# A change to a kernel

A Trainium2 kernel in raw Bass for eight cores. Each change is traced through the code before it is run; then its result is given, and at the end why.

## The inputs

The reference program's inputs, by name, type and shape, before any split over the cores:

~~~text
L0_attn_x: float32 [8, 4096, 1024]
L0_attn_conv_weight: float32 [1024, 1, 4]
L0_attn_conv_bias: float32 [1024]
L0_attn_Wr_w: float32 [1024, 1024]
L0_attn_Wr_b: float32 [1024]
L0_attn_Wi_w: float32 [1024, 1024]
L0_attn_Wi_b: float32 [1024]
L0_attn_log_a: float32 [1024]
L0_attn_out_w: float32 [1024, 1024]
L0_attn_norm_w: float32 [1024]
L0_ffn_W_r: float32 [1024, 1024]
L0_ffn_W_k: float32 [1024, 1024]
L0_ffn_W_v: float32 [1024, 1024]
L0_ffn_mu_r: float32 [1024]
L0_ffn_mu_k: float32 [1024]
~~~

## The kernel

This version passes the check below. Parts that the changes do not touch are left out, as marked.

~~~python
import numpy as np
from contextlib import ExitStack
import concourse.bass as bass
import concourse.mybir as mybir
from concourse.bass_utils import run_bass_kernel_spmd
F32 = mybir.dt.float32
BF16 = mybir.dt.bfloat16
AF = mybir.ActivationFunctionType
ALU = mybir.AluOpType
D = 1024
TOK = 4096
CH = 512
NCH = TOK // CH
KC = D // 128
SUB = CH // 128
LAST = NCH - 1
G = 64
R = 128 // G
NSET = KC // R
HALO = 16
LN_EPS = 1e-5
WARM = 64
RMS_EPS = 1e-6
LOG_CLIP = float(np.log(np.float32(1e-7)))
WNAMES = ("wr", "wi", "ow", "fr", "fk", "fv")
V_LOGA, V_WRB, V_WIB, V_CB, V_MUR, V_MUK, V_TAP = 0, 8, 16, 24, 32, 40, 48
NV = 80
SEMS = (
    "vecs", "nwl",
    "lx0", "lx1", "lx2", "lx3",
    "sto",
    "lQ0", "lQ1", "lQ2", "lQ3",
    "sty0", "sty1", "sty2", "sty3",
    "w_wr0", "w_wr1", "w_wi0", "w_wi1", "w_ow", "w_fr", "w_fk", "w_fva", "w_fvb",
    "g_set", "v_set", "a_set",
    "pt1", "pc", "pr", "pi", "po", "pk", "pf", "pv",
    "ev1", "sgr", "sgi", "xc", "es", "eg", "sqrt", "hb", "oe", "sqo", "sqq",
    "sx", "rl", "sgf", "sv", "n4",
    "bn", "bna", "ln1", "cl", "us", "dl", "uc", "t", "mn", "u", "hs", "hc", "q",
    "x2", "n3", "dd", "xkm", "xk", "xrm", "xr", "fh", "ka", "v", "y",
    "gst", "rs1", "hl1", "kq", "rs3", "rs4",
) + tuple("lX%d%d" % (b, s) for b in range(3) for s in range(4)) + (
    "tr10", "tr11", "tr12", "tr13", "tr30", "tr31", "tr32", "tr33")
def build_nc():
    nc = bass.Bass("TRN2", target_bir_lowering=False)
    x_h = nc.dram_tensor("x", [TOK, D], F32, kind="ExternalInput")
    y_h = nc.dram_tensor("y", [TOK, D], F32, kind="ExternalOutput")
    w_h = {n: nc.dram_tensor(n, [D, D], F32, kind="ExternalInput") for n in WNAMES}
    vecs_h = nc.dram_tensor("vecs", [128, NV], F32, kind="ExternalInput")
    normw_h = nc.dram_tensor("normw", [D], F32, kind="ExternalInput")
    with ExitStack() as st:
        def sb(name, shape, dt):
            return st.enter_context(nc.sbuf_tensor(name, shape, dt))
        S = {n: st.enter_context(nc.semaphore(n)) for n in SEMS}
        w_a = sb("w_a", [128, KC, D], BF16)
        w_b = sb("w_b", [128, KC, D], BF16)
        w_c = sb("w_c", [128, KC, D], BF16)
        wsb = {"wr": w_a, "wi": w_b, "ow": w_c, "fk": w_a, "fr": w_b}
        ident = sb("ident", [128, 128], BF16)
        identg = sb("identg", [128, G], BF16)
# ... lines 61 to 70 left out
        NT = TOK // 128
# ... lines 72 to 91 left out
        gb = sb("gb", [128, KC, CH], F32)
        ob = sb("ob", [128, SUB, D], F32)
        qt = [sb("qt%d" % i, [128, D], F32) for i in range(SUB)]
        ln1 = sb("ln1", [128, SUB, D], BF16)
        ln1F = sb("ln1F", [128, KC, HALO + CH], BF16)
        xc = sb("xc", [128, KC, CH], BF16)
        r16 = sb("r16", [128, KC, CH], BF16)
        tb = sb("tb", [128, KC, CH], BF16)
        dq = sb("dq", [128, KC, CH], BF16)
        hb = sb("hb", [128, KC, CH], BF16)
        ubt = bass.AP(ub, 0, [[KC * (CH + 1), 128], [D, SUB], [1, D]])
        gbt = bass.AP(gb, 0, [[KC * CH, 128], [D, SUB], [1, D]])
        X = [xin[:, :, :], ubt, gbt]
        vout = ob
        n3 = ln1
        dF = bass.AP(ln1, 0, [[SUB * D, 128], [CH, KC], [1, CH]])
        fF = ln1F
        xk, ka = xc, dq
        xr_of = (r16, hb)
        rf = bass.AP(w_c, 0, [[KC * D, 128], [1, KC * D]]).bitcast(F32)
        fva = bass.AP(diag, 0, [[32 * 128, 128], [D, 4], [1, D]])
        fvb = bass.AP(tb, 0, [[KC * CH, 128], [D, 4], [1, D]])
        PS = st.enter_context(nc.psum_tensor("PS", [128, 8 * 512], F32))
        def bank(b):
            return PS[:, b * 512:(b + 1) * 512]
        def tbank(s):
            return PS[:, s * 512:(s + 1) * 512].bitcast(BF16)
        def pair(b):
            return PS[:, b * 512:(b + 2) * 512]
        def rows(h, c, s=None):
            if s is None:
                return h[c * CH:(c + 1) * CH, :].rearrange("(s p) d -> p s d", p=128)
            return h[c * CH + s * 128:c * CH + (s + 1) * 128, :]
        def col(base, m):
            return vecs[:, base + m:base + m + 1]
        class Once:
            def __init__(self, eng):
                self.eng, self.passed = eng, {}
            def wait_ge(self, name, n):
                if n > self.passed.get(name, 0):
                    self.eng.wait_ge(S[name], n)
                    self.passed[name] = n
        def sync_program(sp):
            on = Once(sp)
            def load_x(c, s):
                sp.dma_start(xin[:, s, :], rows(x_h, c, s)).then_inc(S["lx%d" % s], 16)
            def store_o(c):
                on.wait_ge("oe", SUB * (c + 1))
                sp.dma_start(rows(y_h, c), ob[:, :, :]).then_inc(S["sto"], 16)
            def transpose_t1(c):
                for s in range(SUB):
                    on.wait_ge("ln1", SUB * c + s + 1)
                    on.wait_ge("pc", 8 * c)
                    on.wait_ge("hl1", c)
                    sp.dma_start_transpose(ln1F[:, :, HALO + s * 128:HALO + (s + 1) * 128], ln1[:, s, :]
                                           ).then_inc(S["tr1%d" % s], 16)
            def transpose_t3(c):
                for s in range(SUB):
                    on.wait_ge("n3", SUB * c + s + 1)
                    if c >= 1:
                        on.wait_ge("fh", c)
                    else:
                        on.wait_ge("hl1", NCH)
                    sp.dma_start_transpose(fF[:, :, HALO + s * 128:HALO + (s + 1) * 128], n3[:, s, :]
                                           ).then_inc(S["tr3%d" % s], 16)
            def load_q(c):
                for s in range(SUB):
                    if c >= 1:
                        on.wait_ge("x2", SUB * (c - 1) + s + 1)
                    on.wait_ge("sto", 16 * (c + 1))
                    sp.dma_start(qt[s][:, :], rows(y_h, c, s)).then_inc(S["lQ%d" % s], 16)
            def load_X(c, s):
                sp.dma_start(X[c % 3][:, s, :], rows(x_h, c, s)).then_inc(S["lX%d%d" % (c % 3, s)], 16)
            sp.dma_start(vecs[:, :], vecs_h[:, :]).then_inc(S["vecs"], 16)
            for s in range(SUB):
                load_x(0, s)
            for s in range(SUB):
                on.wait_ge("ln1", s + 1)
                load_x(1, s)
            sp.dma_start(nw[:, :], bass.AP(normw_h, 0, [[0, 128], [1, D]])).then_inc(S["nwl"], 16)
            for c in range(NCH):
                if c < LAST:
                    transpose_t1(c + 1)
                else:
                    transpose_t3(0)
                if c == 0:
                    for s in range(SUB):
                        load_x(2, s)
                if c + 3 < NCH:
                    for s in range(SUB):
                        on.wait_ge("ln1", SUB * (c + 2) + s + 1)
                        load_x(c + 3, s)
                if c == 2:
                    load_q(0)
                if c == 5:
                    for s in range(SUB):
                        on.wait_ge("ln1", SUB * LAST + s + 1)
                        load_X(0, s)
                if c == 6:
                    load_q(1)
                if c >= 1:
                    store_o(c - 1)
            on.wait_ge("sqrt", 2 * NCH)
            for s in range(SUB):
                load_X(1, s)
            on.wait_ge("hb", 2 * NCH)
            for s in range(SUB):
                load_X(2, s)
            load_q(2)
            transpose_t3(1)
            store_o(LAST)
            load_q(3)
            for c in range(1, NCH + 1):
                if c < LAST:
                    transpose_t3(c + 1)
                for s in range(SUB):
                    on.wait_ge("y", SUB * (c - 1) + s + 1)
                    sp.dma_start(rows(y_h, c - 1, s), vout[:, s, :]).then_inc(S["sty%d" % s], 16)
                    if c + 2 < NCH:
                        load_X(c + 2, s)
# ... lines 212 to 215 left out
        def gpsimd_program(g):
            on = Once(g)
            step = [0]
            def tt(out, a, b, op):
                if step[0]:
                    on.wait_ge("gst", step[0])
                step[0] += 1
                g.tensor_tensor(out, a, b, op).then_inc(S["gst"], 1)
            def end(out, a, b, op, sem):
                on.wait_ge("gst", step[0])
                g.tensor_tensor(out, a, b, op).then_inc(S[sem], 1)
            def ts(out, a, mul, add):
                if step[0]:
                    on.wait_ge("gst", step[0])
                step[0] += 1
                g.tensor_scalar(out, a, mul, add, ALU.mult, ALU.add).then_inc(S["gst"], 1)
            def ln1_rstd(c, pair):
                on.wait_ge("bna", SUB * c + 2 * pair + 2)
                i = SUB * c + 2 * pair
                ts(tmp[:, 0, i:i + 2], mv[:, i:i + 2, 1], 1.0, LN_EPS)
                end(rs1[:, i:i + 2], tmp[:, 0, i:i + 2], mhalf[:, 0:2], ALU.pow, "rs1")
            def halo(c):
                on.wait_ge("pc", 8 * c)
                g.tensor_copy(ln1F[:, :, HALO - 3:HALO], ln1F[:, :, HALO + CH - 3:HALO + CH]).then_inc(S["hl1"], 1)
            def q_scale(c):
# ... lines 241 to 248 left out
                tt(tmp[:, 6, i:n], tmp[:, 5, i:n], tmp[:, 4, i:n], ALU.subtract)
                tt(tmp[:, 7, i:n], tmp[:, 6, i:n], tmp[:, 1, i:n], ALU.add)
                tt(kk_[:, i:n], tmp[:, 7, i:n], mhalf[:, 0:SUB], ALU.pow)
                end(kmq[:, i:n], kk_[:, i:n], tmp[:, 3, i:n], ALU.mult, "kq")
            def ln3_rstd(c):
                i, n = SUB * c, SUB * (c + 1)
                on.wait_ge("x2", SUB * (c + 1))
                on.wait_ge("sx", SUB * (c + 1))
                ts(tmp[:, 0, i:n], sx1[:, i:n], -1.0 / D, 0.0)
                tt(tmp[:, 1, i:n], tmp[:, 0, i:n], tmp[:, 0, i:n], ALU.mult)
                ts(tmp[:, 2, i:n], sx2[:, i:n], 1.0 / D, LN_EPS)
                tt(tmp[:, 3, i:n], tmp[:, 2, i:n], tmp[:, 1, i:n], ALU.subtract)
                tt(rs3[:, i:n], tmp[:, 3, i:n], mhalf[:, 0:SUB], ALU.pow)
                end(nb3[:, i:n], tmp[:, 0, i:n], rs3[:, i:n], ALU.mult, "rs3")
            def ln4_rstd(c, s):
# ... lines 264 to 266 left out
                on.wait_ge("sv", SUB * c + s + 1)
                tt(tmp[:, 0, i:n], va[:, i:n, 0], va[:, i:n, 1], ALU.add)
                ts(tmp[:, 1, i:n], tmp[:, 0, i:n], -1.0 / D, 0.0)
                tt(tmp[:, 2, i:n], tmp[:, 1, i:n], tmp[:, 1, i:n], ALU.mult)
                ts(tmp[:, 3, i:n], vq[:, i:n], 1.0 / D, LN_EPS)
                tt(tmp[:, 4, i:n], tmp[:, 3, i:n], tmp[:, 2, i:n], ALU.subtract)
                tt(rs4[:, i:n], tmp[:, 4, i:n], mhalf[:, 0:1], ALU.pow)
                tt(tmp[:, 5, i:n], tmp[:, 1, i:n], rs4[:, i:n], ALU.mult)
                end(nb4[:, i:n], tmp[:, 5, i:n], kmq[:, i:n], ALU.subtract, "rs4")
            def weight(name, sem, lo=0, hi=D):
                g.dma_start(wsb[name][:, :, lo:hi],
                            w_h[name][:, lo:hi].rearrange("(k p) d -> p k d", p=128)
                            ).then_inc(S[sem], 16)
            def weight_fv(dst, k, sem):
                g.dma_start(dst, w_h["fv"][k * 128:(k + 4) * 128, :].rearrange("(k p) d -> p k d", p=128)
                            ).then_inc(S[sem], 16)
            g.iota(ob[:, 0, 0:128], [[1, 128]], channel_multiplier=-1,
                   allow_small_or_imprecise_dtypes=True).then_inc(S["g_set"], 1)
            for i, v in enumerate(constvals):
                g.memset(cdb[:, i:i + 1], float(v))
            g.memset(mhalf[:, :], -0.5)
            g.memset(ln1F[:, :, HALO - 3:HALO], 0.0)
            g.memset(ub[:, :, 0:1], 0.0)
            g.memset(hcar[:, :], 0.0).then_inc(S["g_set"], 1)
            on.wait_ge("lx1", 16)
            weight("wr", "w_wr0", 0, 512)
            on.wait_ge("g_set", 2)
            ln1_rstd(0, 0)
            weight("wr", "w_wr1", 512, D)
            ln1_rstd(0, 1)
            weight("wi", "w_wi0", 0, 512)
            weight("wi", "w_wi1", 512, D)
            for c in range(NCH):
                if c == 0:
                    ln1_rstd(1, 0)
                    ln1_rstd(1, 1)
                if c + 1 < NCH:
                    halo(c + 1)
                if c == 0:
                    on.wait_ge("tr13", 16)
                    weight("ow", "w_ow")
                if c + 2 < NCH:
                    ln1_rstd(c + 2, 0)
                    ln1_rstd(c + 2, 1)
                if c == LAST - 1:
                    q_scale(0)
                    ln3_rstd(0)
                if c == LAST:
                    on.wait_ge("pc", 8 * NCH)
                    g.memset(fF[:, :, HALO - 1:HALO], 0.0).then_inc(S["hl1"], 1)
                    on.wait_ge("pr", 8 * NCH)
                    weight("fk", "w_fk")
                    weight_fv(fva, 0, "w_fva")
                    on.wait_ge("pi", 8 * NCH)
                    weight("fr", "w_fr")
                    q_scale(1)
                    on.wait_ge("hs", 8 * NCH)
                    weight_fv(fvb, 4, "w_fvb")
            ln3_rstd(1)
            for c in range(NCH):
                if c >= 1:
                    ln4_rstd(c - 1, 2)
                    ln4_rstd(c - 1, 3)
                if c + 2 < NCH:
                    q_scale(c + 2)
                ln4_rstd(c, 0)
                ln4_rstd(c, 1)
                if c + 2 < NCH:
                    ln3_rstd(c + 2)
            ln4_rstd(LAST, 2)
            ln4_rstd(LAST, 3)
        def tensor_program(pe):
            on = Once(pe)
            def gate(c, name, sem, m):
                for k in range(KC):
                    mm = pe.matmul(bank(m), wsb[name][:, k, m * 128:(m + 1) * 128], xc[:, k, :],
                                   start=(k == 0), stop=(k == KC - 1))
                mm.then_inc(S[sem], 1)
            def conv(p, lo, n, last):
                for tap in range(4):
                    at = HALO - 3 + tap + lo
                    for j in range(R):
                        for i in range(R):
                            m = R * p + j
                            mm = pe.matmul(PS[G * j:G * j + G, (R * p + i) * 512 + lo:(R * p + i) * 512 + lo + n],
                                           diag[G * i:G * i + G, m * 4 + tap, 0:G],
                                           ln1F[G * i:G * i + G, m, at:at + n],
                                           start=(tap == 0), stop=(tap == 3))
                            if last and tap == 3 and j == R - 1:
                                mm.then_inc(S["pc"], 1)
            def transposed(name, c):
                for s in range(SUB):
                    on.wait_ge("%s%d" % (name, s), 16 * c)
            def token_group(act, rhs, sem, j):
                s, half = j // 2, j % 2
                for k in range(KC):
                    mm = pe.matmul(bank(j), act[:, k, s * 128:(s + 1) * 128],
                                   rhs(k)[:, half * 512:(half + 1) * 512],
                                   start=(k == 0), stop=(k == KC - 1))
                mm.then_inc(S[sem], 1)
            def ow(k):
                return w_c[:, k, :]
            def fr(k):
                return w_b[:, k, :]
            def fv(k):
                return fva[:, k, :] if k < 4 else fvb[:, k - 4, :]
            on.wait_ge("v_set", 1)
            for _ in range(WARM):
                pe.matmul(bank(5)[:, 0:128], ident[:, :], ident[:, :], start=True, stop=True)
            def transpose_first(s):
                on.wait_ge("ln1", s + 1)
                if s >= 2:
                    on.wait_ge("ev1", s - 1)
                for j in range(KC):
                    mm = pe.transpose(tbank(6 + s % 2)[:, j * 128:(j + 1) * 128],
                                      ln1[:, s, j * 128:(j + 1) * 128], ident[:, :])
                mm.then_inc(S["pt1"], 1)
            transpose_first(0)
            transpose_first(1)
            on.wait_ge("a_set", 1 + 22)
            on.wait_ge("v_set", 12)
            on.wait_ge("ev1", 2)
            for p in range(NSET - 1):
                conv(p, 0, 256, False)
            transpose_first(2)
            transpose_first(3)
            on.wait_ge("ev1", 4)
            for p in range(NSET - 1):
                conv(p, 256, 256, True)
            conv(NSET - 1, 0, 256, False)
            conv(NSET - 1, 256, 256, True)
            for c in range(NCH):
                on.wait_ge("xc", 8 * (c + 1))
                for m in range(KC):
                    on.wait_ge("w_wr%d" % (m // 4), 16)
                    if c >= 2:
                        on.wait_ge("oe", SUB * (c - 2) + m // 2 + 1)
                    gate(c, "wr", "pr", m)
                for m in range(KC):
                    on.wait_ge("w_wi%d" % (m // 4), 16)
                    on.wait_ge("sgr", 8 * c + m + 1)
                    gate(c, "wi", "pi", m)
                if c < LAST:
                    transposed("tr1", c + 1)
                    for p in range(NSET):
                        on.wait_ge("sgi", 8 * c + R * (p + 1))
                        conv(p, 0, CH, True)
                if c >= 1:
                    on.wait_ge("w_ow", 16)
                    on.wait_ge("hb", 2 * c)
                    for j in range(8):
                        if c < LAST:
                            on.wait_ge("xc", 8 * (c + 1) + j + 1)
                        else:
                            on.wait_ge("sgi", 8 * c + j + 1)
                        token_group(hb, ow, "po", j)
            for c in range(NCH):
                on.wait_ge("w_fk", 16)
                on.wait_ge("xk", c + 1)
                for m in range(KC):
                    if c == 0:
                        on.wait_ge("oe", SUB * (LAST - 1) + m // 2 + 1)
                    else:
                        on.wait_ge("v", 8 * (c - 1) + m + 1)
                    for k in range(KC):
                        mm = pe.matmul(bank(m), wsb["fk"][:, k, m * 128:(m + 1) * 128], xk[:, k, :],
                                       start=(k == 0), stop=(k == KC - 1))
                    mm.then_inc(S["pk"], 1)
                if c == 0:
                    on.wait_ge("hb", 2 * NCH)
                    for j in range(8):
                        on.wait_ge("rl", j // 2 + 1)
                        token_group(hb, ow, "po", j)
                on.wait_ge("w_fr", 16)
                on.wait_ge("xr", c + 1)
                for j in range(8):
                    if c == 0:
                        on.wait_ge("oe", SUB * LAST + j // 2 + 1)
                    else:
                        on.wait_ge("rl", 4 * c + j // 2 + 1)
                    token_group(xr_of[c % 2], fr, "pf", j)
                on.wait_ge("w_fva", 16)
                on.wait_ge("w_fvb", 16)
                on.wait_ge("ka", 2 * (c + 1))
                for j in range(8):
                    on.wait_ge("sgf", 4 * c + j // 2 + 1)
                    token_group(ka, fv, "pv", j)
        def scalar_program(a):
            on = Once(a)
            junk_of = {"n": 0, 0: None, 1: None}
            def square(src, acc, sem, n):
                i = junk_of["n"] % 2
                if junk_of[i]:
                    on.wait_ge(*junk_of[i])
                junk_of[i] = (sem, n)
                junk_of["n"] += 1
                a.activation(junk[i][:, 0:src.free_size()], src, AF.Square, bias=0.0, scale=1.0,
                             accum_out=acc).then_inc(S[sem], 1)
            def sig_r(c, m):
                on.wait_ge("pr", 8 * c + m + 1)
                if c >= 1:
                    on.wait_ge("us", 8 * c)
                    on.wait_ge("es", 8 * c)
                a.activation(r16[:, m, :], bank(m), AF.Sigmoid, bias=col(V_WRB, m), scale=1.0
                             ).then_inc(S["sgr"], 1)
            def sig_i(c, m):
                on.wait_ge("pi", 8 * c + m + 1)
                if c >= 1:
                    on.wait_ge("hs", 8 * c)
                a.activation(tb[:, m, :], bank(m), AF.Sigmoid, bias=col(V_WIB, m), scale=1.0
                             ).then_inc(S["sgi"], 1)
            def evict_xc(c, m):
                on.wait_ge("pc", 8 * c + m + 1)
                if c >= 1:
                    on.wait_ge("pi", 8 * c)
                    on.wait_ge("t", 2 * (c - 1) + m // 4 + 1)
                a.activation(xc[:, m, :], bank(m), AF.Identity, bias=col(V_CB, m), scale=1.0
                             ).then_inc(S["xc"], 1)
            def exp_s(c, m):
                on.wait_ge("uc", 2 * c + m // 4 + 1)
                a.activation(ub[:, m, 1:CH + 1], r16[:, m, :], AF.Exp, bias=0.0,
                             scale=lcol[:, 1, m:m + 1]).then_inc(S["es"], 1)
            def exp_g(c, m):
                on.wait_ge("dl", 2 * c + m // 4 + 1)
                if c >= 1:
                    on.wait_ge("hb", 2 * c)
                    on.wait_ge("hc", c)
                a.activation(gb[:, m, :], dq[:, m, :], AF.Exp, bias=0.0,
                             scale=lcol[:, 0, m:m + 1]).then_inc(S["eg"], 1)
            def sqrt(c, hf):
                on.wait_ge("mn", 2 * c + hf + 1)
                on.wait_ge("eg", 8 * (c + 1))
                fs = slice(4 * hf, 4 * hf + 4)
                a.activation(dq[:, fs, :], ub[:, fs, 1:CH + 1], AF.Sqrt, bias=1.0, scale=-1.0
                             ).then_inc(S["sqrt"], 1)
            def cast_h(c, hf):
                on.wait_ge("hs", 8 * c + 4 * hf + 4)
                if c >= 1:
                    on.wait_ge("po", 8 * c)
                a.activation(hb[:, 4 * hf:4 * hf + 4, :], gb[:, 4 * hf:4 * hf + 4, :], AF.Copy,
                             bias=0.0, scale=1.0).then_inc(S["hb"], 1)
            def evict_o(c, s):
                on.wait_ge("po", 8 * c + 2 * s + 2)
                if c >= 1:
                    on.wait_ge("sto", 16 * c)
                a.activation(ob[:, s, :], pair(2 * s), AF.Copy, bias=0.0, scale=1.0
                             ).then_inc(S["oe"], 1)
            def square_o(c, s):
                i = SUB * c + s
                on.wait_ge("lQ%d" % s, 16 * (c + 1))
                square(qt[s][:, :], so[:, i:i + 1], "sqo", i + 1)
            def square_q(c, s):
                i = SUB * c + s
                on.wait_ge("q", i + 1)
                square(qt[s][:, :], qq[:, i:i + 1], "sqq", i + 1)
            def square_x2(c, s):
                i = SUB * c + s
                on.wait_ge("x2", i + 1)
                square(X[c % 3][:, s, :], sx2[:, i:i + 1], "sx", i + 1)
            def relu(c, h):
                on.wait_ge("pk", 8 * c + 2 * h + 2)
                if c >= 1:
                    on.wait_ge("pv", 8 * c)
                else:
                    on.wait_ge("u", 2 * NCH)
                a.activation(ka[:, 2 * h:2 * h + 2, :], pair(2 * h), AF.Relu, bias=0.0, scale=1.0
                             ).then_inc(S["rl"], 1)
            def sig_f(c, s):
                on.wait_ge("pf", 8 * c + 2 * s + 2)
                if c >= 1:
                    on.wait_ge("v", 8 * (c - 1) + 2 * s + 2)
                else:
                    on.wait_ge("po", 8 * NCH)
                a.activation(rf[:, s * D:(s + 1) * D], pair(2 * s), AF.Sigmoid, bias=0.0, scale=1.0
                             ).then_inc(S["sgf"], 1)
            def square_v(c, s):
                i = SUB * c + s
                on.wait_ge("v", 8 * c + 2 * s + 2)
                square(vout[:, s, :], vq[:, i:i + 1], "sv", i + 1)
            def norm4(c, s):
                i = SUB * c + s
                on.wait_ge("rs4", i + 1)
                a.activation(vout[:, s, :], vout[:, s, :], AF.Identity, bias=nb4[:, i:i + 1],
                             scale=rs4[:, i:i + 1]).then_inc(S["n4"], 1)
            on.wait_ge("g_set", 2)
            on.wait_ge("vecs", 16)
            a.activation(lcol[:, 2, :], vecs[:, V_LOGA:V_LOGA + KC], AF.Sigmoid, bias=0.0, scale=1.0
                         ).then_inc(S["a_set"], 1)
            on.wait_ge("v_set", 128 // G)
            for n in range(22):
                a.activation(diag[:, n, 0:G], identg[:, :], AF.Copy, bias=0.0,
                             scale=vecs[:, V_TAP + n:V_TAP + n + 1]).then_inc(S["a_set"], 1)
            on.wait_ge("a_set", 1)
            a.activation(lcol[:, 3, :], lcol[:, 2, :], AF.Ln, bias=0.0, scale=1.0
                         ).then_inc(S["a_set"], 1)
            for s in range(SUB):
                on.wait_ge("pt1", s + 1)
                a.activation(ln1F[:, 0:KC, HALO + s * 128:HALO + (s + 1) * 128], tbank(6 + s % 2), AF.Copy,
                             bias=0.0, scale=1.0).then_inc(S["ev1"], 1)
            for m in range(KC):
                evict_xc(0, m)
            for c in range(NCH):
                if c >= 1:
                    for hf in range(2):
                        sqrt(c - 1, hf)
                for m in range(KC):
                    sig_r(c, m)
                for m in range(KC):
                    if m == 4 and c >= 1:
                        for hf in range(2):
                            cast_h(c - 1, hf)
                    if m == 6:
                        for s in range(SUB):
                            if c == 3:
                                square_o(0, s)
                            elif c == 5:
                                square_q(0, s)
                    sig_i(c, m)
                    if m == 3 and c == 0:
                        for n in range(4):
                            exp_s(0, n)
                        for n in range(4):
                            exp_g(0, n)
                if c == 0:
                    for m in range(KC):
                        evict_xc(1, m)
                    for m in range(4, KC):
                        exp_s(0, m)
                    for m in range(4, KC):
                        exp_g(0, m)
                elif c < LAST:
# ... lines 598 to 604 left out
                    for s in range(SUB):
                        if c == LAST - 1:
                            evict_o(c - 1, s)
                            square_x2(0, s)
                        else:
                            exp_g(c, 2 * s)
                            exp_g(c, 2 * s + 1)
                            evict_o(c - 1, s)
                    if c == LAST - 1:
                        for m in range(KC):
                            exp_g(c, m)
                else:
                    square_o(1, 0)
                    square_o(1, 1)
# ... lines 619 to 634 left out
            for c in range(NCH):
                if c == 0:
# ... lines 637 to 663 left out
                    square_q(2, 3)
                else:
                    if c + 2 < NCH:
                        square_o(c + 2, 0)
# ... lines 668 to 700 left out
        def vector_program(v):
            on = Once(v)
            def ln1_stats(c, s):
                i = SUB * c + s
                on.wait_ge("lx%d" % s, 16 * (c + 1))
                for half in range(2):
                    v.bn_stats(bnst[:, i, 6 * half:6 * half + 6],
                               xin[:, s, half * 512:(half + 1) * 512]).then_inc(S["bn"], 1)
                on.wait_ge("bn", 2 * i + 2)
                v.bn_aggr(mv[:, i, :], bnst[:, i, :]).then_inc(S["bna"], 1)
            def ln1_norm(c, s):
                i = SUB * c + s
                on.wait_ge("rs1", 2 * c + s // 2 + 1)
                on.wait_ge("bna", i + 1)
                if c == 1:
                    on.wait_ge("pt1", s + 1)
                elif c >= 2:
                    on.wait_ge("tr1%d" % s, 16 * (c - 1))
                v.tensor_scalar(ln1[:, s, :], xin[:, s, :], mv[:, i, 0:1], rs1[:, i:i + 1],
                                ALU.subtract, ALU.mult).then_inc(S["ln1"], 1)
            def scan_r(c, m):
                on.wait_ge("sgr", 8 * c + m + 1)
                v.tensor_single_scalar(r16[:, m, :], r16[:, m, :], lcol[:, 2, m:m + 1], ALU.min
                                       ).then_inc(S["cl"], 1)
                on.wait_ge("cl", 8 * c + m + 1)
                if c >= 1:
                    on.wait_ge("uc", 2 * c)
                    on.wait_ge("sqrt", 2 * c)
                v.tensor_tensor_scan(ub[:, m, 1:CH + 1], r16[:, m, :],
                                     bass.AP(lcol, 3 * KC + m, [[4 * KC, 128], [0, CH]]),
                                     ub[:, m, 0:1], ALU.add, ALU.min).then_inc(S["us"], 1)
            def steps(c, hf):
                on.wait_ge("us", 8 * c + 4 * hf + 4)
                if c >= 1:
                    on.wait_ge("u", 2 * c)
                v.tensor_tensor(dq[:, 4 * hf:4 * hf + 4, :], ub[:, 4 * hf:4 * hf + 4, 1:CH + 1],
                                ub[:, 4 * hf:4 * hf + 4, 0:CH], ALU.subtract).then_inc(S["dl"], 1)
            def carry_r(c, hf):
                on.wait_ge("dl", 2 * c + hf + 1)
                v.tensor_copy(ub[:, 4 * hf:4 * hf + 4, 0], ub[:, 4 * hf:4 * hf + 4, CH]
                              ).then_inc(S["uc"], 1)
            def mul_t(c, hf):
                on.wait_ge("sgi", 8 * c + 4 * hf + 4)
                v.tensor_tensor(tb[:, 4 * hf:4 * hf + 4, :], tb[:, 4 * hf:4 * hf + 4, :],
                                xc[:, 4 * hf:4 * hf + 4, :], ALU.mult).then_inc(S["t"], 1)
            def min_s(c, hf):
                on.wait_ge("es", 8 * c + 4 * hf + 4)
                v.tensor_single_scalar(ub[:, 4 * hf:4 * hf + 4, 1:CH + 1],
                                       ub[:, 4 * hf:4 * hf + 4, 1:CH + 1], 1.0 - 1e-6, ALU.min
                                       ).then_inc(S["mn"], 1)
            def mul_u(c, hf):
                on.wait_ge("sqrt", 2 * c + hf + 1)
                on.wait_ge("t", 2 * c + hf + 1)
                fs = slice(4 * hf, 4 * hf + 4)
                v.tensor_tensor(tb[:, fs, :], tb[:, fs, :],
                                dq[:, fs, :], ALU.mult).then_inc(S["u"], 1)
            def scan_h(c, m):
                on.wait_ge("u", 2 * c + m // 4 + 1)
                on.wait_ge("eg", 8 * c + m + 1)
                if c >= 1:
                    on.wait_ge("hc", c)
                v.tensor_tensor_scan(gb[:, m, :], gb[:, m, :], tb[:, m, :], hcar[:, m:m + 1],
                                     ALU.mult, ALU.add).then_inc(S["hs"], 1)
            def carry_h(c):
                on.wait_ge("hs", 8 * (c + 1))
                v.tensor_copy(hcar[:, :], gb[:, :, CH - 1]).then_inc(S["hc"], 1)
            def mul_q(c, s):
                i = SUB * c + s
                on.wait_ge("sqo", i + 1)
                on.wait_ge("nwl", 16)
                v.scalar_tensor_tensor(qt[s][:, :], qt[s][:, :], 1.0, nw[:, :], ALU.mult, ALU.mult,
                                       accum_out=qa[:, i:i + 1]).then_inc(S["q"], 1)
            def add_x2(c, s):
                i = SUB * c + s
                xt = X[c % 3][:, s, :]
                on.wait_ge("lX%d%d" % (c % 3, s), 16 * (c // 3 + 1))
                on.wait_ge("sqq", i + 1)
                on.wait_ge("kq", c + 1)
                v.scalar_tensor_tensor(xt, qt[s][:, :], kk_[:, i:i + 1], xt, ALU.mult, ALU.add,
                                       accum_out=sx1[:, i:i + 1]).then_inc(S["x2"], 1)
            def norm3(c, s):
                i = SUB * c + s
                on.wait_ge("rs3", c + 1)
                on.wait_ge("sx", i + 1)
                if c >= 1:
                    on.wait_ge("tr3%d" % s, 16 * c)
                    on.wait_ge("xkm", 8 * c)
                    on.wait_ge("xrm", 8 * c)
                else:
                    on.wait_ge("tr1%d" % s, 16 * (NCH - 1))
                v.tensor_scalar(n3[:, s, :], X[c % 3][:, s, :], rs3[:, i:i + 1], nb3[:, i:i + 1],
                                ALU.mult, ALU.add).then_inc(S["n3"], 1)
            def shift_diff(c):
                for s in range(SUB):
                    on.wait_ge("tr3%d" % s, 16 * (c + 1))
                if c >= 1:
                    on.wait_ge("fh", c)
                v.tensor_tensor(dF, fF[:, :, HALO:HALO + CH], fF[:, :, HALO - 1:HALO + CH - 1], ALU.subtract
                                ).then_inc(S["dd"], 1)
                on.wait_ge("dd", c + 1)
            def mix(c, out, vec, mul_sem, sem):
                for m in range(KC):
                    v.tensor_single_scalar(out[:, m, :], dF[:, m, :], col(vec, m), ALU.mult
                                           ).then_inc(S[mul_sem], 1)
                on.wait_ge(mul_sem, 8 * (c + 1))
                v.tensor_tensor(out[:, :, :], out[:, :, :], fF[:, :, HALO - 1:HALO + CH - 1], ALU.add
                                ).then_inc(S[sem], 1)
            def mix_k(c):
                if c >= 1:
                    on.wait_ge("pk", 8 * c)
                else:
                    on.wait_ge("t", 2 * NCH)
                    on.wait_ge("pi", 8 * NCH)
                mix(c, xk, V_MUK, "xkm", "xk")
            def mix_r(c):
                if c >= 2:
                    on.wait_ge("pf", 8 * (c - 1))
                elif c == 1:
                    on.wait_ge("po", 8 * NCH)
                else:
                    on.wait_ge("us", 8 * NCH)
                    on.wait_ge("es", 8 * NCH)
                mix(c, xr_of[c % 2], V_MUR, "xrm", "xr")
            def halo_f(c):
                on.wait_ge("xk", c + 1)
                on.wait_ge("xr", c + 1)
                v.tensor_copy(fF[:, :, HALO - 1], fF[:, :, HALO + CH - 1]).then_inc(S["fh"], 1)
            def square_k(c, hf):
                on.wait_ge("rl", 4 * c + 2 * hf + 2)
                v.tensor_tensor(ka[:, 4 * hf:4 * hf + 4, :], ka[:, 4 * hf:4 * hf + 4, :],
                                ka[:, 4 * hf:4 * hf + 4, :], ALU.mult).then_inc(S["ka"], 1)
            def evict_v(c, j):
# ... lines 833 to 837 left out
                if c >= 1:
                    on.wait_ge("sty%d" % s, 16 * c)
                else:
                    on.wait_ge("sto", 16 * NCH)
                v.scalar_tensor_tensor(vout[:, s, cols], bank(j), 1.0,
                                       rf[:, s * D + half * 512:s * D + (half + 1) * 512],
                                       ALU.mult, ALU.mult, accum_out=va[:, i, half:half + 1]
                                       ).then_inc(S["v"], 1)
            def add_y(c, s):
                on.wait_ge("n4", SUB * c + s + 1)
                v.tensor_tensor(vout[:, s, :], vout[:, s, :], X[c % 3][:, s, :], ALU.add
                                ).then_inc(S["y"], 1)
            on.wait_ge("g_set", 1)
            v.tensor_single_scalar(ident[:, :], ob[:, 0, 0:128], 0.0, ALU.is_equal
                                   ).then_inc(S["v_set"], 1)
            on.wait_ge("v_set", 1)
            v.tensor_tensor(identg[:, :], ident[:, 0:64], ident[:, 64:128], ALU.add
                            ).then_inc(S["v_set"], 1)
            on.wait_ge("v_set", 2)
            on.wait_ge("vecs", 16)
            for n in range(22, 32):
                v.tensor_single_scalar(diag[:, n, 0:G], identg[:, :], vecs[:, V_TAP + n:V_TAP + n + 1],
                                       ALU.mult).then_inc(S["v_set"], 1)
            for s in range(SUB):
                ln1_stats(0, s)
                if s % 2 == 1:
                    ln1_norm(0, s - 1)
                    ln1_norm(0, s)
            on.wait_ge("a_set", 24)
            v.tensor_single_scalar(lcol[:, 0, :], lcol[:, 3, :], 8.0, ALU.mult).then_inc(S["v_set"], 1)
            v.tensor_single_scalar(lcol[:, 1, :], lcol[:, 3, :], 16.0, ALU.mult).then_inc(S["v_set"], 1)
            v.tensor_scalar(lcol[:, 2, :], lcol[:, 3, :], -8.0, 1e-30, ALU.mult, ALU.max
                            ).then_inc(S["v_set"], 1)
            on.wait_ge("v_set", 15)
            v.reciprocal(lcol[:, 3, :], lcol[:, 2, :]).then_inc(S["v_set"], 1)
            on.wait_ge("v_set", 16)
            v.tensor_single_scalar(lcol[:, 2, :], lcol[:, 3, :], -LOG_CLIP, ALU.mult
                                   ).then_inc(S["v_set"], 1)
            on.wait_ge("v_set", 17)
            v.tensor_single_scalar(lcol[:, 3, :], lcol[:, 3, :], 80.0, ALU.mult
                                   ).then_inc(S["v_set"], 1)
            on.wait_ge("v_set", 18)
            for s in range(SUB):
                ln1_stats(1, s)
                if s % 2 == 1:
                    ln1_norm(1, s - 1)
                    ln1_norm(1, s)
            for c in range(NCH):
                if c >= 1:
                    if c == LAST:
                        for s in range(SUB):
                            norm3(0, s)
                    for hf in range(2):
                        mul_u(c - 1, hf)
                    for m in range(KC):
                        scan_h(c - 1, m)
                    carry_h(c - 1)
                    if c == LAST:
                        shift_diff(0)
                for m in range(KC):
                    scan_r(c, m)
                    if m == 3:
                        steps(c, 0)
                        carry_r(c, 0)
                        mul_t(c, 0)
                    if m == 6:
                        mul_t(c, 1)
                if c == LAST:
                    mix_k(0)
                steps(c, 1)
                carry_r(c, 1)
                if c + 2 < NCH:
                    for s in range(SUB):
                        ln1_stats(c + 2, s)
                elif c == LAST - 1:
                    for s in range(SUB):
                        add_x2(0, s)
                if c == 4:
                    for s in range(SUB):
                        mul_q(0, s)
                min_s(c, 0)
# ... lines 919 to 928 left out
            for c in range(NCH):
                if c == 0:
# ... lines 931 to 938 left out
                    for s in range(SUB):
                        mul_q(2, s)
                else:
                    add_y(c - 1, 0)
                    add_y(c - 1, 1)
# ... lines 944 to 983 left out
_NC_CACHE = {}
def kernel(L0_attn_x, L0_attn_conv_weight, L0_attn_conv_bias, L0_attn_Wr_w,
# ... lines 986 to 991 left out
    def f32(a):
        return np.asarray(a, dtype=np.float32)
    def per_feature(a):
        return f32(a).reshape(KC, 128, -1).transpose(1, 0, 2).reshape(128, -1)
    perm = np.arange(D).reshape(NSET, R, R, G).transpose(0, 2, 1, 3).reshape(D)
    x = f32(L0_attn_x)
    shared = {
        "wr": np.ascontiguousarray(f32(L0_attn_Wr_w).T[perm][:, perm]),
        "wi": np.ascontiguousarray(f32(L0_attn_Wi_w).T[perm][:, perm]),
        "ow": np.ascontiguousarray(f32(L0_attn_out_w).T[perm]),
        "fr": np.ascontiguousarray(f32(L0_ffn_W_r).T),
# ... lines 1003 to 1020 left out
~~~

## The check

Each version is built for the chip and then run in the instruction-level simulator with its race detector on. The run must end, and the outputs must be finite and agree with the reference within bounds. A version can fail by a data race, a semaphore race, a deadlock, NaN or inf, wrong values, a read of memory that it has not written, or a refusal by the build. The simulator fills memory that was never written with NaN and refuses most reads of bytes that still belong to an earlier tile.

## Change 1, to the kernel above

~~~diff
--- before.py
+++ after.py
@@ -31,7 +31,10 @@
     "sto",
     "lQ0", "lQ1", "lQ2", "lQ3",
     "sty0", "sty1", "sty2", "sty3",
-    "w_wr0", "w_wr1", "w_wi0", "w_wi1", "w_ow", "w_fr", "w_fk", "w_fva", "w_fvb",
+    "w_ow", "w_fr", "w_fk", "w_fva", "w_fvb",
+    "lwr0", "lwr1", "lwr2", "lwr3", "lwr4", "lwr5", "lwr6", "lwr7",
+    "lwi0", "lwi1", "lwi2", "lwi3", "lwi4", "lwi5", "lwi6", "lwi7",
+    "cwa", "cwv",
     "g_set", "v_set", "a_set",
     "pt1", "pc", "pr", "pi", "po", "pk", "pf", "pv",
     "ev1", "sgr", "sgi", "xc", "es", "eg", "sqrt", "hb", "oe", "sqo", "sqq",
@@ -112,6 +115,8 @@
         fva = bass.AP(diag, 0, [[32 * 128, 128], [D, 4], [1, D]])
         fvb = bass.AP(tb, 0, [[KC * CH, 128], [D, 4], [1, D]])
         PS = st.enter_context(nc.psum_tensor("PS", [128, 8 * 512], F32))
+        stage = {"wr": [gbt[:, k, :] for k in range(4)] + [t[:, :] for t in qt],
+                 "wi": [ob[:, k, :] for k in range(4)] + [gbt[:, k, :] for k in range(4)]}
         def bank(b):
             return PS[:, b * 512:(b + 1) * 512]
         def tbank(s):
@@ -163,8 +168,21 @@
             def load_X(c, s):
                 sp.dma_start(X[c % 3][:, s, :], rows(x_h, c, s)).then_inc(S["lX%d%d" % (c % 3, s)], 16)
             sp.dma_start(vecs[:, :], vecs_h[:, :]).then_inc(S["vecs"], 16)
+            def load_w(name, k):
+                sp.dma_start(stage[name][k], w_h[name][k * 128:(k + 1) * 128, :]).then_inc(S["l%s%d" % (name, k)], 16)
             for s in range(SUB):
                 load_x(0, s)
+            for k in range(KC):
+                load_w("wr", k)
+            on.wait_ge("v_set", 1)
+            for k in range(4):
+                load_w("wi", k)
+            for k in range(4, KC):
+                if k < 7:
+                    on.wait_ge("cwa", k - 3)
+                else:
+                    on.wait_ge("cwv", 1)
+                load_w("wi", k)
             for s in range(SUB):
                 on.wait_ge("ln1", s + 1)
                 load_x(1, s)
@@ -182,6 +200,7 @@
                         on.wait_ge("ln1", SUB * (c + 2) + s + 1)
                         load_x(c + 3, s)
                 if c == 2:
+                    on.wait_ge("cwv", 9)
                     load_q(0)
                 if c == 5:
                     for s in range(SUB):
@@ -288,14 +307,9 @@
             g.memset(ln1F[:, :, HALO - 3:HALO], 0.0)
             g.memset(ub[:, :, 0:1], 0.0)
             g.memset(hcar[:, :], 0.0).then_inc(S["g_set"], 1)
-            on.wait_ge("lx1", 16)
-            weight("wr", "w_wr0", 0, 512)
             on.wait_ge("g_set", 2)
             ln1_rstd(0, 0)
-            weight("wr", "w_wr1", 512, D)
             ln1_rstd(0, 1)
-            weight("wi", "w_wi0", 0, 512)
-            weight("wi", "w_wi1", 512, D)
             for c in range(NCH):
                 if c == 0:
                     ln1_rstd(1, 0)
@@ -339,6 +353,13 @@
             on = Once(pe)
             def gate(c, name, sem, m):
                 for k in range(KC):
+                    if c == 0 and m == 0:
+                        if name == "wr":
+                            on.wait_ge("cwa", min(k + 1, 3))
+                            on.wait_ge("cwv", max(k - 2, 0))
+                        else:
+                            on.wait_ge("cwa", 3 + (k + 1) // 2)
+                            on.wait_ge("cwv", 5 + k // 2 + 1)
                     mm = pe.matmul(bank(m), wsb[name][:, k, m * 128:(m + 1) * 128], xc[:, k, :],
                                    start=(k == 0), stop=(k == KC - 1))
                 mm.then_inc(S[sem], 1)
@@ -398,12 +419,10 @@
             for c in range(NCH):
                 on.wait_ge("xc", 8 * (c + 1))
                 for m in range(KC):
-                    on.wait_ge("w_wr%d" % (m // 4), 16)
                     if c >= 2:
                         on.wait_ge("oe", SUB * (c - 2) + m // 2 + 1)
                     gate(c, "wr", "pr", m)
                 for m in range(KC):
-                    on.wait_ge("w_wi%d" % (m // 4), 16)
                     on.wait_ge("sgr", 8 * c + m + 1)
                     gate(c, "wi", "pi", m)
                 if c < LAST:
@@ -488,6 +507,8 @@
                              scale=lcol[:, 1, m:m + 1]).then_inc(S["es"], 1)
             def exp_g(c, m):
                 on.wait_ge("dl", 2 * c + m // 4 + 1)
+                if c == 0:
+                    on.wait_ge("cwv", 9)
                 if c >= 1:
                     on.wait_ge("hb", 2 * c)
                     on.wait_ge("hc", c)
@@ -548,6 +569,10 @@
                 on.wait_ge("rs4", i + 1)
                 a.activation(vout[:, s, :], vout[:, s, :], AF.Identity, bias=nb4[:, i:i + 1],
                              scale=rs4[:, i:i + 1]).then_inc(S["n4"], 1)
+            def cast_w(name, k):
+                on.wait_ge("l%s%d" % (name, k), 16)
+                a.activation(wsb[name][:, k, :], stage[name][k], AF.Copy, bias=0.0, scale=1.0
+                             ).then_inc(S["cwa"], 1)
             on.wait_ge("g_set", 2)
             on.wait_ge("vecs", 16)
             a.activation(lcol[:, 2, :], vecs[:, V_LOGA:V_LOGA + KC], AF.Sigmoid, bias=0.0, scale=1.0
@@ -559,11 +584,18 @@
             on.wait_ge("a_set", 1)
             a.activation(lcol[:, 3, :], lcol[:, 2, :], AF.Ln, bias=0.0, scale=1.0
                          ).then_inc(S["a_set"], 1)
-            for s in range(SUB):
+            def evict_first(s):
                 on.wait_ge("pt1", s + 1)
                 a.activation(ln1F[:, 0:KC, HALO + s * 128:HALO + (s + 1) * 128], tbank(6 + s % 2), AF.Copy,
                              bias=0.0, scale=1.0).then_inc(S["ev1"], 1)
-            for m in range(KC):
+            cast_w("wr", 0)
+            evict_first(0)
+            evict_first(1)
+            cast_w("wr", 1)
+            cast_w("wr", 2)
+            evict_first(2)
+            evict_first(3)
+            for m in range(4):
                 evict_xc(0, m)
             for c in range(NCH):
                 if c >= 1:
@@ -571,6 +603,8 @@
                         sqrt(c - 1, hf)
                 for m in range(KC):
                     sig_r(c, m)
+                    if c == 0 and m < 4:
+                        cast_w("wi", 2 * m + 1)
                 for m in range(KC):
                     if m == 4 and c >= 1:
                         for hf in range(2):
@@ -863,6 +897,14 @@
                 if s % 2 == 1:
                     ln1_norm(0, s - 1)
                     ln1_norm(0, s)
+            def cast_w(name, k):
+                on.wait_ge("l%s%d" % (name, k), 16)
+                v.tensor_copy(wsb[name][:, k, :], stage[name][k]).then_inc(S["cwv"], 1)
+            for k in range(3, KC):
+                cast_w("wr", k)
+            for m in range(4, KC):
+                on.wait_ge("pc", m + 1)
+                v.tensor_single_scalar(xc[:, m, :], bank(m), col(V_CB, m), ALU.add).then_inc(S["xc"], 1)
             on.wait_ge("a_set", 24)
             v.tensor_single_scalar(lcol[:, 0, :], lcol[:, 3, :], 8.0, ALU.mult).then_inc(S["v_set"], 1)
             v.tensor_single_scalar(lcol[:, 1, :], lcol[:, 3, :], 16.0, ALU.mult).then_inc(S["v_set"], 1)
@@ -877,6 +919,9 @@
             v.tensor_single_scalar(lcol[:, 3, :], lcol[:, 3, :], 80.0, ALU.mult
                                    ).then_inc(S["v_set"], 1)
             on.wait_ge("v_set", 18)
+            for m in range(4):
+                cast_w("wi", 2 * m)
+                scan_r(0, m)
             for s in range(SUB):
                 ln1_stats(1, s)
                 if s % 2 == 1:
@@ -895,7 +940,8 @@
                     if c == LAST:
                         shift_diff(0)
                 for m in range(KC):
-                    scan_r(c, m)
+                    if c >= 1 or m >= 4:
+                        scan_r(c, m)
                     if m == 3:
                         steps(c, 0)
                         carry_r(c, 0)
~~~

### Trace

1. Diff, hunk by hunk.
- SEMS: drops w_wr0/1 and w_wi0/1; adds lwr0..7, lwi0..7, cwa, cwv.
- `stage`: wr blocks in gbt 0..3 and qt0..3; wi blocks in ob 0..3 and gbt 0..3.
- sync: 16 f32 loads with waits on v_set, cwa and cwv; load_q(0) waits cwv 9.
- gpsimd: four casting weight DMAs and the lx1 wait go.
- tensor: gate waits on cwa/cwv at c = 0, m = 0; w_wr/w_wi waits go.
- scalar: exp_g waits cwv 9 at c = 0; cast_w writes w_a/w_b; evict_first split; evict_xc(0, m) only for m < 4; wi casts among sig_r.
- vector: casts wr 3..7, evicts xc 4..7 from banks 4..7, casts wi 0, 2, 4, 6 between scan_r(0, 0..3), and skips those scans later.

2. Names and count. `"l%s%d" % (name, k)` gives lwr0..lwi7, all listed. The printed tuple formerly held 101 names; minus 4 plus 18 is 115, under the 256 on the core, of which some are reserved. No SBUF is added. `gbt[:, k, :]` covers 1024 of gb's 4096 f32 per partition, so four blocks fit exactly, the same size as an ob or qt row.

3. Are the loads legal? Source and destination are both f32, so no cast happens on the sync queue. The cast moves to `AF.Copy` and `tensor_copy` into bf16 SBUF. Row k*128+p goes to partition p of `wsb[name][:, k, :]`, the same layout as the removed rearrange. Each load has its own semaphore, waited at 16, the full count.

4. Cast counters. Scalar order: wr0, wr1, wr2 give cwa 1..3; wi1, 3, 5, 7 give 4..7. Vector order: wr3..7 give cwv 1..5; wi0, 2, 4, 6 give 6..9. Each counter has one engine incrementing.
Gate wr: k = 0 waits cwa 1; k = 2 waits cwa 3; k = 3 waits cwv 1; k = 7 waits cwv 5. These match.
Gate wi: k = 0 waits cwv 6 (wi0); k = 1 cwa 4 (wi1); k = 2 cwv 7; k = 3 cwa 5; k = 4 cwv 8; k = 6 cwv 9; k = 7 cwa 7 (wi7). Every slice is written before its first matmul. m = 1..7 and later chunks follow on the same PE, past the waits.

5. Does a wi load overwrite a stage block still being read? wi4 into gbt 0 waits cwa 1 (wr0 read), wi5 cwa 2, wi6 cwa 3, wi7 cwv 1 (wr3 read, the first vector cast). Correct. wi0 into ob 0 meets the iota data there: sync waits v_set 1, posted by the `ident` instruction that reads it and that itself waited g_set 1.

6. Later owners of the staging memory.
- gb: exp_g(0, 0) runs after sig_i(0, 0), which waits pi 1; PE produced that only after cwa 7 and cwv 9. All wi casts from gb are complete, besides `on.wait_ge("cwv", 9)`.
- ob: evict_o(0, s) waits po, posted by PE after the same gate. Ordered.
- qt: wr4..7 are cwv 2..5; load_q(0) waits cwv 9. Ordered.

7. Vector eviction of xc. `v.tensor_single_scalar(xc[:, m, :], bank(m), col(V_CB, m), ALU.add)` has one PSUM input, a [P,1] f32 scalar from vecs (waited at 16) and a bf16 SBUF output: legal for this engine. Wait pc m+1: conv increments on j = 1, tap 3, once per bank in order. pc 1..6 come from sets 0..2 in the second half, pc 7 and 8 from the last call. At pc 5 bank 4 is complete, while PE goes on to bank 5 and then 6 and 7; at pc 7 bank 6 is complete and only bank 7 is being written. Scalar reads only 0..3 meanwhile. No bank is shared. The next PE write, gate wr, waits xc 8.

8. Is xc now a semaphore race, with two engines incrementing? The c = 0 wait is for 8, which needs all four scalar and all four vector increments. An increment from evict_xc(1, m) cannot stand in: it waits pi 8, which follows the xc 8 wait on PE. Later waits are 16 and above, from scalar alone. No threshold can be met by the wrong increments. The xc overwrite and mul_t reads also descend from the xc 8 wait through pi and sgi.

9. Deadlock: the first trips by hand. Sync issues x and wr loads unblocked; v_set 1 needs only iota. Scalar does wr0, then evict_first(0), (1) on pt1 1, 2, which come from ln1 1, 2; then wr1, wr2 and evict_first(2), (3). PE transposes 2 and 3 need ev1 1, 2. Vector finishes ln1_norm(0, 3), casts wr3..7, and waits pc 5..8. PE's conv needs a_set 23, v_set 12 and ev1 2, then 4; scalar and vector post all of these first. xc reaches 8, gate wr runs all m without sgr, and pr 1..8 post. sig_r(0, 0..3) and wi odd casts proceed once lwi1, 3, 5, 7 land; their loads need only cwa 3 and cwv 1. Vector's scan_r(0, m) needs sgr m+1, available. No cycle so far.

10. Moving four scans ahead of ln1_stats(1): does sgr 4 need chunk 1? No; it needs only xc for chunk 0 and the wr casts. load_x(1, s) waits ln1 of chunk 0 and sits after the wi loads, which have been released. Vector then normalises chunk 1 with rs1 from gpsimd, whose `ln1_rstd(1, ..)` needs only bna. steps(0, 0) finds us 4, uc 1 follows, and scalar's exp_s(0, 0..3) moves on. cl counts are still 1..4 then 5..8.

11. Inputs to the earlier scans: lcol rows 2 and 3 are final at v_set 18, waited just before. `ub[:, :, 0:1]` is memset by gpsimd; vector waited only g_set 1 directly, so is it ordered? gpsimd waits g_set 2 before posting rs1, and ln1_norm(0) waited rs1. This closes it. a_set 24 is posted before any scalar cast.

12. Removed blocks. The lx1 wait guarded only the weight DMA, since ln1_rstd has its own bna wait; g_set 2 remains. w_a and w_b reloads still wait pr and pi at 8*NCH, after every gate read. Lines 212 to 215 and parts of the programs are left out.

13. Weighing: no fault is found. The riskiest new access is wi4..7 and then exp_g over gb, closed by the cwa k-3 and cwv 1 waits and by PE's cwa 7 / cwv 9 wait ahead of pi 1. The shared xc counter is next, closed by its wait for all 8. The forecast is a pass.

Verdict before the run: it passes the check (chance of passing: 88 in 100).

### Result

The version passed the check. It also gave the right result on a Trainium2 chip.

## Why change 1 passed

A near version failed with a semaphore race:

~~~text
SemaphoreRace: Activation (I-5922) waits for semaphore $120 lw0 >= 16, which can be met by SP (I-8140) (incremented it to 16) and also by SP (I-8149) (incremented it to 32): on hardware the wait may pass after either.
~~~

From that version to this one:

~~~diff
--- before.py
+++ after.py
@@ -33,5 +33,6 @@
     "sty0", "sty1", "sty2", "sty3",
     "w_ow", "w_fr", "w_fk", "w_fva", "w_fvb",
-    "lw0", "lw1", "lw2", "lw3", "lw4", "lw5", "lw6", "lw7",
+    "lwr0", "lwr1", "lwr2", "lwr3", "lwr4", "lwr5", "lwr6", "lwr7",
+    "lwi0", "lwi1", "lwi2", "lwi3", "lwi4", "lwi5", "lwi6", "lwi7",
     "cwa", "cwv",
     "g_set", "v_set", "a_set",
@@ -169,5 +170,5 @@
             sp.dma_start(vecs[:, :], vecs_h[:, :]).then_inc(S["vecs"], 16)
             def load_w(name, k):
-                sp.dma_start(stage[name][k], w_h[name][k * 128:(k + 1) * 128, :]).then_inc(S["lw%d" % k], 16)
+                sp.dma_start(stage[name][k], w_h[name][k * 128:(k + 1) * 128, :]).then_inc(S["l%s%d" % (name, k)], 16)
             for s in range(SUB):
                 load_x(0, s)
@@ -570,5 +571,5 @@
                              scale=rs4[:, i:i + 1]).then_inc(S["n4"], 1)
             def cast_w(name, k):
-                on.wait_ge("lw%d" % k, 16 if name == "wr" else 32)
+                on.wait_ge("l%s%d" % (name, k), 16)
                 a.activation(wsb[name][:, k, :], stage[name][k], AF.Copy, bias=0.0, scale=1.0
                              ).then_inc(S["cwa"], 1)
@@ -898,5 +899,5 @@
                     ln1_norm(0, s)
             def cast_w(name, k):
-                on.wait_ge("lw%d" % k, 16 if name == "wr" else 32)
+                on.wait_ge("l%s%d" % (name, k), 16)
                 v.tensor_copy(wsb[name][:, k, :], stage[name][k]).then_inc(S["cwv"], 1)
             for k in range(3, KC):
~~~

The easiest break is weight loads that are still in flight when a cast starts. Sync issues `load_w("wr", k)` eight times, then waits only `on.wait_ge("v_set", 1)` before wi 0. That wait says nothing about the cast of wr 0. Separate semaphores, `S["l%s%d" % (name, k)]`, with `on.wait_ge("l%s%d" % (name, k), 16)`, leave one possible increment for each wait.

In the near version both matrices used `S["lw%d" % k]`. The message names an Activation wait for lw0 >= 16 and two SP increments, I-8140 to 16 and I-8149 to 32; these are the wr 0 and wi 0 loads, the only two that raise lw0. The same likely holds for lw1 to lw7: wi 4 waits for `cwa` 1, the cast of wr 0, while wr 4 is cast on the vector engine. The message names only lw0.

The rule is the message's. The Trainium skill's DMA page gives the harm: with two DMAs in flight on one semaphore, early engine completions of the second can fill the count before the first has landed, so a cast could read stale staging bytes. That harm was not run here.

Rewriting gb is held by `cwa` and `cwv` waits, and xc's two writers by PE's wait for all 8.

The trace in hindsight. The forecast was right. Step 3 decided it: "Each load has its own semaphore, waited at 16, the full count" is the very line that the near version lacked. One step is too narrow: step 10 says that sgr 4 "needs only xc for chunk 0 and the wr casts", but `sig_r(0, 3)` follows the scalar casts of wi 1, 3 and 5, so it also needs lwi1, lwi3 and lwi5. Its answer, that chunk 1 is not needed, stands. The recount gives 101 names before and 115 after, `cwa` 7 and `cwv` 9, as the trace had. Step 8's claim that later xc increments come "from scalar alone" rests partly on the left-out lines 598 to 604; its case for the wait on 8 does not. The simulator result settles step 9's deadlock question and step 11's ordering of the ub memset for this program there; the chip run is separate evidence of a right result.

To carry over. When weight loads for two matrices are issued ahead from one queue, check that no wait for one load's 16 is on a semaphore that two loads share, unless a wait on the first one's completion or on its consumer orders the second load's issue; a wait on another block's cast need not do so.
